# Multi-head attention with residual, then a routed sixteen-expert feed-forward layer

A Trainium2 kernel in raw Bass, and a series of changes to it. Each change is traced through the code, then its result is given.

Attention runs over 8 batches of 4 head groups. For each group the tensor engine forms 16 `score_q` products, whose row maxima the vector engine takes, and 16 `score_k` products, which the scalar engine exponentiates into `probs` and `weigh_values` multiplies with the values into `ps_ctx`. The query and key projections are split into high and low parts, stored in `q_rows` and `k_rows` and loaded by group into `q_aug` and `k_aug`; from row `SHIFT_ROW` on, `q_aug` takes the shift found from the maxima and `k_aug` holds -1.0. Four PSUM banks rotate among the maxima scores, projections and transposes under `wait_bank`, and three more hold the `score_k` products. A feed-forward phase then normalises, gates and runs 17 networks per batch, and the order between engines inside a phase is kept by hand-placed semaphore waits.

## The inputs

The reference program's inputs, by name, type and shape:

~~~text
L0_attn_embeddings: float32 [8, 512, 128]
L0_attn_w_qkv: float32 [128, 384]
L0_ffn_gate_w: float32 [16, 128]
L0_ffn_expert_bias: float32 [16]
L0_ffn_w_gate: float32 [16, 128, 128]
L0_ffn_w_up: float32 [16, 128, 128]
L0_ffn_w_down: float32 [16, 128, 128]
L0_ffn_shared_gate_w: float32 [128, 128]
L0_ffn_shared_up_w: float32 [128, 128]
L0_ffn_shared_down_w: float32 [128, 128]
~~~

## The kernel

This version passes the check below. Parts that the changes do not touch are left out, as marked.

~~~python
import math
from contextlib import ExitStack
import concourse.bass as bass
from concourse import mybir
F32 = mybir.dt.float32
F32R = mybir.dt.float32r
ALU = mybir.AluOpType
ACT = mybir.ActivationFunctionType
AX_X = mybir.AxisListType.X
P = 128
BATCHES, SEQ, HIDDEN = 8, 512, 128
HEADS, HEAD = 16, 8
TILES = SEQ // P
GROUP = 4
GROUPS = HEADS // GROUP
UNITS = BATCHES * GROUPS
PAIR = 2
ROWS = 32
SHIFT_ROW = 3 * HEAD
AHEAD = 2
UNIT = TILES * GROUP
SCORES = GROUPS * UNIT
TURN = 56
SCORE_SLOT = [i % 3 if i < TURN else (TURN - i) % 3 for i in range(SCORES)]
BANKS = 4
WINDOW = 3
WEIGH_AFTER = [11, 14, 20, 23, 26, 29, 32, 35, 41, 44, 47, 50, 56, 59, 62, SCORES + 2]
MAX_AFTER = [2, 20, 32, 50]
QK_AFTER = [5, 8]
V_AFTER = 17
CONTEXT_AFTER = [38, 53]
X1_AFTER, GATE_AFTER, COMBINE_AFTER = 41, 47, 56
# ... lines 33 to 52 left out
USES = bank_uses()
BANK = {use: n % BANKS for n, use in enumerate(USES)}
# ... lines 55 to 79 left out
V_COLUMN = [j * ROWS // PAIR for j in range(PAIR)]
EXPERTS, TOP_K = 16, 8
NETS = EXPERTS + 1
ROUTE_SCALE = 2.826
EPS = 1e-5
STRUCK = -3e38
DMA = 16
ATT_SCALE = 1.0 / math.sqrt(HIDDEN)
def slot_user_before(i):
    j = i - 1
    while SCORE_SLOT[j % SCORES] != SCORE_SLOT[i]:
        j -= 1
    return j
def q_head_tile(i):
    return (i + 2) % GROUP, i // GROUP % TILES
def slot_loads(times):
    return DMA * 2 * times
def build(nc, x, xT, w_qkv, w_nets, w_downs, gate_wT, expert_bias, out):
    q_rows = nc.dram_tensor("q_rows", [HEADS, ROWS, SEQ], F32).ap()
    k_rows = nc.dram_tensor("k_rows", [HEADS, ROWS, SEQ], F32).ap()
    shift_rows = nc.dram_tensor("shift_rows", [2, GROUP * TILES, P], F32).ap()
    combine_rows = nc.dram_tensor("combine_rows", [EXPERTS, SEQ], F32).ap()
    x_tiles = x.rearrange("b (t p) d -> p (b t) d", p=P)
    out_tiles = out.rearrange("b (t p) d -> p (b t) d", p=P)
    with ExitStack() as whole:
        def keep(name, shape, dt=F32):
            return whole.enter_context(nc.sbuf_tensor(name, shape, dt))
# ... lines 107 to 116 left out
class RouteState:
    def __init__(self, nc, ctx, combine_rows):
        def sb(name, shape, dt=F32):
            return ctx.enter_context(nc.sbuf_tensor(name, shape, dt))
        def sem(name):
            return ctx.enter_context(nc.semaphore(name))
        self.combine_rows = combine_rows
        self.x1 = sb("x1", [P, TILES, HIDDEN])
        self.x1T = sb("x1T", [P, SEQ])
        self.x1T_high = sb("x1T_high", [P, SEQ], F32R)
        self.x1T_low = sb("x1T_low", [P, SEQ], F32R)
        self.stats = sb("stats", [P, 2, TILES, 6])
        self.moments = sb("moments", [P, 2, TILES, 2])
        self.shifted = sb("shifted", [P, 2, TILES])
        self.scale = sb("scale", [P, 2, TILES])
        self.minus_half = sb("minus_half", [P, TILES])
        self.epsilon = sb("epsilon", [P, TILES])
        self.ones = sb("ones", [P, SEQ])
        self.gate_w = sb("gate_w", [P, EXPERTS])
        self.bias = sb("bias", [P, EXPERTS])
        self.decay = sb("decay", [P, TILES, EXPERTS])
        self.decay1 = sb("decay1", [P, TILES, EXPERTS])
        self.score = sb("score", [P, TILES, EXPERTS])
        self.select = sb("select", [P, TILES, EXPERTS])
        self.top = sb("top", [P, TILES, TOP_K])
        self.struck = sb("struck", [P, TILES, EXPERTS])
        self.chosen = sb("chosen", [P, TILES, EXPERTS])
        self.picked = sb("picked", [P, TILES, EXPERTS])
        self.total = sb("total", [P, TILES])
        self.inverse = sb("inverse_total", [P, TILES])
        self.combine = sb("combine", [P, TILES, EXPERTS])
        self.combine_T = sb("combine_T", [EXPERTS, SEQ])
        self.weights = sb("weights", [P, EXPERTS, SEQ])
        self.consts_set = sem("consts_set")
        self.consts_loaded = sem("consts_loaded")
        self.downs_loaded = sem("downs_loaded")
        self.moments_ready = [sem("moments_in"), sem("moments_out")]
        self.shifted_ready = [sem("shifted_in"), sem("shifted_out")]
        self.scale_ready = [sem("scale_in"), sem("scale_out")]
        self.x1_ready = sem("x1_ready")
        self.x1_kept = sem("x1_kept")
        self.x1_turned = sem("x1_turned")
        self.x1T_ready = sem("x1T_ready")
        self.x1T_highs = sem("x1T_highs")
        self.x1T_split = sem("x1T_split")
        self.gates_ready = sem("gates_ready")
        self.decayed = sem("decayed")
        self.combine_ready = sem("combine_ready")
        self.combine_turned = sem("combine_turned")
        self.combine_copied = sem("combine_copied")
        self.combine_written = sem("combine_written")
        self.weights_loaded = [sem(f"weights_loaded{i}") for i in range(4)]
class ContextState:
    def __init__(self, nc, ctx):
        self.context_T = ctx.enter_context(nc.sbuf_tensor("context_T", [P, PAIR, SEQ], F32))
        self.inverse = ctx.enter_context(nc.sbuf_tensor("inverse", [P, PAIR, TILES, GROUP], F32))
        self.context = ctx.enter_context(nc.sbuf_tensor("context", [P, TILES, PAIR, GROUP, HEAD], F32))
        self.ps_turned = ctx.enter_context(nc.psum_tensor("ps_turned", [P, SEQ], F32))
        self.copied = ctx.enter_context(nc.semaphore("context_copied"))
        self.turned = ctx.enter_context(nc.semaphore("context_turned"))
        self.ready = ctx.enter_context(nc.semaphore("context_ready"))
        self.added = ctx.enter_context(nc.semaphore("context_added"))
def turn_context(pe, c, ident, pair, odd, dst):
    pe.wait_ge(c.copied, pair + 1)
    for t in range(TILES):
        last = pe.transpose(dst[:, t * P:(t + 1) * P], c.context_T[:, odd, t * P:(t + 1) * P], ident[:])
    last.then_inc(c.turned, 1)
def normalise_context(dve, c, pair, wait_added, src):
    turned = src[:].rearrange("p (t h c) -> p t h c", t=TILES, h=GROUP)
    dve.wait_ge(c.turned, pair + 1)
    for j, at in enumerate(V_COLUMN):
        dve.reciprocal(c.inverse[:, j], turned[:, :, :, at + HEAD])
    dve.drain()
    if wait_added:
        dve.wait_ge(c.added, pair)
    for j, at in enumerate(V_COLUMN):
        last = dve.tensor_tensor(c.context[:, :, j], turned[:, :, :, at:at + HEAD],
                                 c.inverse[:, j].unsqueeze(3).to_broadcast([P, TILES, GROUP, HEAD]),
                                 ALU.mult)
    last.then_inc(c.ready, 1)
def add_context(pool, c, stream, pair, b, second):
    pool.wait_ge(c.ready, pair + 1)
    n = PAIR * GROUP * HEAD
    cols = stream[:, bass.ds(b * TILES, TILES), second * n:(second + 1) * n]
    pool.tensor_tensor(cols, cols, c.context[:].rearrange("p t j h e -> p t (j h e)"),
                       ALU.add).then_inc(c.added, 1)
def take_moments(dve, r, tile, i):
    for t in range(TILES):
        dve.bn_stats(r.stats[:, i, t, :], tile(t))
    dve.drain()
    for t in range(TILES):
        last = dve.bn_aggr(r.moments[:, i, t, :], r.stats[:, i, t, :])
    last.then_inc(r.moments_ready[i], 1)
def take_scale(pool, r, b, i):
# ... lines 211 to 214 left out
    pool.tensor_tensor(r.scale[:, i, :], r.shifted[:, i, :], r.minus_half[:], ALU.pow
                       ).then_inc(r.scale_ready[i], 1)
def normalise(dve, r, dst, tile, b, i, done):
    dve.wait_ge(r.scale_ready[i], b + 1)
    for t in range(TILES):
        last = dve.tensor_scalar(dst[:, t, :], tile(t), r.moments[:, i, t, 0:1], r.scale[:, i, t:t + 1],
                                 ALU.subtract, ALU.mult)
    last.then_inc(done, 1)
def stream_tile(stream, b):
    return lambda t: stream[:, bass.ds(b * TILES + t, 1), :].rearrange("p o d -> p (o d)")
def normalise_stream(dve, r, stream, b, first):
    if not first:
        dve.wait_ge(r.x1_turned, b)
        dve.wait_ge(r.x1_kept, b)
    normalise(dve, r, r.x1, stream_tile(stream, b), b, 0, r.x1_ready)
def keep_x1(pool, r, stream, b):
    pool.wait_ge(r.x1_ready, b + 1)
    pool.tensor_tensor(stream[:, bass.ds(b * TILES, TILES), :], r.x1[:],
                       r.ones[:].rearrange("p (t d) -> p t d", t=TILES), ALU.mult).then_inc(r.x1_kept, 1)
def turn_x1(pe, r, ident, dst, b):
    pe.wait_ge(r.x1_ready, b + 1)
    for t in range(TILES):
        last = pe.transpose(dst[:, t * P:(t + 1) * P], r.x1[:, t, :], ident[:])
    last.then_inc(r.x1_turned, 1)
def copy_x1T(act, r, src, b, first):
    act.wait_ge(r.x1_turned, b + 1)
    if not first:
        act.wait_ge(r.x1T_split, b)
        act.wait_ge(r.gates_ready, b)
    act.copy(r.x1T[:], src[:]).then_inc(r.x1T_ready, 1)
def round_x1T(act, r):
    act.copy(r.x1T_high[:], r.x1T[:]).then_inc(r.x1T_highs, 1)
def split_x1T(dve, r, b):
    dve.wait_ge(r.x1T_highs, b + 1)
    dve.tensor_tensor(r.x1T_low[:], r.x1T[:], r.x1T_high[:].bitcast(F32), ALU.subtract
                      ).then_inc(r.x1T_split, 1)
def gate(pe, r, dst, b):
    pe.wait_ge(r.x1T_ready, b + 1)
    for t in range(TILES):
        last = pe.matmul(dst[:, t * EXPERTS:(t + 1) * EXPERTS], r.x1T[:, t * P:(t + 1) * P],
                         r.gate_w[:], start=True, stop=True)
    last.then_inc(r.gates_ready, 1)
def decay_gates(act, r, src, b):
    act.wait_ge(r.gates_ready, b + 1)
    act.activation(r.decay[:].rearrange("p t e -> p (t e)"), src[:, 0:TILES * EXPERTS], ACT.Exp,
                   scale=-1.0).then_inc(r.decayed, 1)
def select_experts(dve, r, b, part):
    if part == 0:
        dve.wait_ge(r.decayed, b + 1)
# ... lines 264 to 277 left out
    if part == 2:
# ... lines 279 to 286 left out
        dve.scalar_tensor_tensor(out=r.combine[:], in0=r.picked[:], scalar=ROUTE_SCALE,
                                 in1=r.inverse[:].unsqueeze(2).to_broadcast([P, TILES, EXPERTS]),
                                 op0=ALU.mult, op1=ALU.mult).then_inc(r.combine_ready, 1)
def turn_combine(pe, r, ident, dst, b):
    pe.wait_ge(r.combine_ready, b + 1)
    for t in range(TILES):
        last = pe.transpose(dst[0:EXPERTS, t * P:(t + 1) * P], r.combine[:, t, :], ident[:])
    last.then_inc(r.combine_turned, 1)
def copy_combine(act, r, src, b, first):
    act.wait_ge(r.combine_turned, b + 1)
    if not first:
        for loaded in r.weights_loaded:
            act.wait_ge(loaded, DMA * b)
    act.copy(r.combine_T[:], src[0:EXPERTS, :]).then_inc(r.combine_copied, 1)
def write_combine(sp, r, b):
    sp.wait_ge(r.combine_copied, b + 1)
    sp.dma_start(r.combine_rows, r.combine_T[:]).then_inc(r.combine_written, DMA)
    sp.wait_ge(r.combine_written, DMA * (b + 1))
def load_weights(sp, r, i):
    sp.dma_start(r.weights[:, 4 * i:4 * i + 4, :],
                 r.combine_rows[4 * i:4 * i + 4, :].unsqueeze(0).to_broadcast([P, 4, SEQ])
                 ).then_inc(r.weights_loaded[i], DMA)
def attention(nc, r, c, stream, nets_high, nets_low, nets_down, ident, x_tiles, xT, w_qkv,
              w_nets, w_downs, gate_wT, expert_bias, q_rows, k_rows, shift_rows):
    with ExitStack() as ctx:
        def sb(name, shape, dt=F32):
            return ctx.enter_context(nc.sbuf_tensor(name, shape, dt))
        def psum(name, shape):
            return ctx.enter_context(nc.psum_tensor(name, shape, F32))
        def sem(name):
            return ctx.enter_context(nc.semaphore(name))
# ... lines 318 to 328 left out
        shift_raw = sb("shift_raw", [GROUP * TILES, P])
        shift = sb("shift", [GROUP * TILES, 2, P], F32R)
        net_raw = sb("net_raw", [P, 2 * P])
        ps_bank = [psum(f"ps_bank{i}", [P, SEQ]) for i in range(BANKS - 1)] + [c.ps_turned]
        ps_k = [psum(f"ps_k{i}", [P, SEQ]) for i in range(3)]
        ps_ctx = psum("ps_ctx", [P, SEQ])
        def bank(*use):
            return ps_bank[BANK[use]]
        xT_loaded = sem("xT_loaded")
        w_loaded = sem("w_loaded")
        stream_loaded = sem("stream_loaded")
        pads_set = sem("pads_set")
        v_pads_set = sem("v_pads_set")
        pads_written = sem("pads_written")
        ident_zeroed = sem("ident_zeroed")
# ... lines 344 to 369 left out
        def _(sp):
            def load_xT(column):
                sp.dma_start(xT_sb[:], xT[:, bass.ds(column, SEQ)]).then_inc(xT_loaded, DMA)
            def load_slot(g):
                sp.dma_start(k_aug[:, g, :].bitcast(F32),
# ... lines 375 to 379 left out
            def write_rows(b):
                def write(rows, part, i, r):
                    sp.dma_start(rows[:, r * HEAD:(r + 1) * HEAD, :], part[:, i, :].bitcast(F32)
                                 ).then_inc(rows_written, DMA)
# ... lines 384 to 403 left out
            def body(b, first=False, last=False):
                for g in range(GROUPS):
                    u = GROUPS * b + g
                    if g == 0 and not last:
                        column = (b + 1) * SEQ
                        if not first:
                            column = sp.snap(column)
                        sp.wait_ge(v_projected, b + 1)
                        load_xT(column)
                    if not last or g == 0:
                        if not (first and g == 0):
                            sp.wait_ge(scores_k, UNIT * u)
                        if g > 0:
                            sp.wait_ge(rows_written, 6 * DMA * (b + 2))
                        load_slot((g + 3) % GROUPS)
                    if not last or g < GROUPS - 1:
                        spread_shift(u + 1, (g + 1) % GROUPS)
                    if g == 0 and not last:
                        sp.wait_ge(slot_loaded[3], slot_loads(b + 1))
                        write_rows(b + 1)
            load_xT(0)
            sp.dma_start(w_sb[:], w_qkv).then_inc(w_loaded, DMA)
            sp.wait_ge(pads_set, 2)
            sp.dma_start(q_rows[:, SHIFT_ROW:ROWS, :], q_aug[:, 0, :].bitcast(F32)).then_inc(pads_written, DMA)
            sp.dma_start(k_rows[:, SHIFT_ROW:ROWS, :], k_aug[:, 0, :].bitcast(F32)).then_inc(pads_written, DMA)
            write_rows(0)
            sp.wait_ge(pads_written, 2 * DMA)
# ... lines 431 to 451 left out
        def _(pool):
            def place_v(u, g):
                at = V_COLUMN[g % PAIR]
                pool.tensor_tensor(v_ones[:, g, :, :, at:at + HEAD],
                                   v_stage[:, :, g * GROUP * HEAD:(g + 1) * GROUP * HEAD]
                                   .rearrange("p t (h e) -> p t h e", h=GROUP),
                                   r.ones[:, 0:HIDDEN].rearrange("p (t h e) -> p t h e", t=TILES, h=GROUP),
                                   ALU.mult).then_inc(v_placed, 1)
            def split_shift(u):
                pool.wait_ge(shift_staged, u + 1)
                pool.wait_ge(shift_written, DMA * u)
                pool.tensor_tensor(shift[:, 0, :], shift_raw[:], r.ones[0:GROUP * TILES, 0:P], ALU.mult
# ... lines 464 to 475 left out
            def load_net(e):
                pool.dma_start(net_raw[:], w_nets[:, bass.ds(e * 2 * P, 2 * P)]).then_inc(net_loaded, DMA)
            def split_net(e):
                high = nets_high[:, bass.ds(e, 1), :, :].rearrange("p a b c -> p (a b c)")
                low = nets_low[:, bass.ds(e, 1), :, :].rearrange("p a b c -> p (a b c)")
                pool.wait_ge(net_loaded, DMA * (e + 1))
                pool.tensor_tensor(high, net_raw[:], r.ones[:, 0:2 * P], ALU.mult).then_inc(net_high, 1)
                pool.wait_ge(net_high, e + 1)
                pool.tensor_tensor(low, net_raw[:], high.bitcast(F32), ALU.subtract).then_inc(net_split, 1)
                pool.wait_ge(net_split, e + 1)
            def body(b, first=False, last=False):
                for g in range(GROUPS):
                    u = GROUPS * b + g
                    if not (last and g == GROUPS - 1):
                        split_shift(u + 1)
                    if not (first and g == 0) and not (last and g > 0):
                        pool.wait_ge(context_step, 4 * u)
                        pool.wait_ge(v_staged, b + 1 if g == 0 else b + 2)
                        place_v(u + 3, (g + 3) % GROUPS)
                    if g == 0 and not last:
                        split_qk(b + 1, 0)
                        split_qk(b + 1, 1)
                    if last and g == 2:
                        take_scale(pool, r, 0, 0)
                        keep_x1(pool, r, stream, 0)
                    if g == 2 and not first:
                        add_context(pool, c, stream, 2 * b - 1, b - 1, 1)
                    if g == 3:
                        add_context(pool, c, stream, 2 * b, b, 0)
                    if first and g > 0:
                        split_net(g - 1)
                        load_net(g)
                    elif not first and not last and g in (1, 3):
                        split_net(2 * b + 1 + g // 2)
                        load_net(2 * b + 2 + g // 2)
                    elif last and g < 2:
                        split_net(NETS - 2 + g)
                        if g == 0:
                            load_net(NETS - 1)
# ... lines 515 to 520 left out
            for g in range(GROUPS):
                at = V_COLUMN[g % PAIR] + HEAD
                pool.memset(v_ones[:, g, :, :, at:at + 1], 1.0).then_inc(v_pads_set, 1)
            pool.memset(r.ones[:], 1.0).then_inc(r.consts_set, 1)
            pool.memset(r.minus_half[:], -0.5).then_inc(r.consts_set, 1)
# ... lines 526 to 538 left out
        def _(act):
            def copy_context(pair, odd, first):
                act.wait_ge(context_step, 4 * PAIR * (pair + 1))
                if not first:
                    act.wait_ge(c.turned, pair - 1)
                act.copy(c.context_T[:, odd, :], ps_ctx[:]).then_inc(c.copied, 1)
            def stage_shift(u, src):
                act.wait_ge(maxima_turned, u + 1)
                act.wait_ge(shift_split, u)
                act.copy(shift_raw[:], src[0:GROUP * TILES, 0:P]).then_inc(shift_staged, 1)
            def first_shift(src):
                act.wait_ge(maxima_turned, 1)
                act.copy(shift_raw[:], src[0:GROUP * TILES, 0:P]).then_inc(shift_staged, 1)
                act.copy(shift[:, 0, :], src[0:GROUP * TILES, 0:P]).then_inc(shift_high, 1)
            def stage_qk(b, i, src):
                act.wait_ge(qk_projected, 2 * b + i + 1)
                act.wait_ge(qk_split, 2 * (b - 1) + i + 1)
                act.copy(qk_raw[:, i, :], src[:]).then_inc(qk_staged, 1)
            def first_qk(i, src):
                act.wait_ge(qk_projected, i + 1)
                act.copy(qk_raw[:, i, :], src[:]).then_inc(qk_staged, 1)
                act.copy(qk_high[:, i, :], src[:]).then_inc(qk_highs, 1)
            def stage_v(b, src, first):
                act.wait_ge(v_projected, b + 1)
                if not first:
                    act.wait_ge(v_placed, GROUPS * b)
                act.copy(v_stage[:].rearrange("p t d -> p (t d)"), src[:]).then_inc(v_staged, 1)
            def body(b, first=False, last=False):
                for g in range(GROUPS):
                    u = GROUPS * b + g
                    for t in range(TILES):
                        for h in range(GROUP):
                            i = UNIT * g + 4 * t + h
                            if h == 0 and not (first and g == 0):
                                act.wait_ge(context_step, TILES * (u - 1) + t + 1)
                            act.wait_ge(scores_k, SCORES * b + i + 1)
                            act.activation(probs[:, t, h, :], ps_k[SCORE_SLOT[i]][:], ACT.Exp,
                                           scale=ATT_SCALE).then_inc(exp_done, 1)
                            if i == 2 and not first:
                                copy_context(2 * b - 1, 1, False)
                            if i == 35:
                                copy_context(2 * b, 0, first)
                            if i == QK_AFTER[0] and not last:
                                stage_qk(b + 1, 0, bank("qk", 0))
                            if i == QK_AFTER[1] and not last:
                                stage_qk(b + 1, 1, bank("qk", 1))
                            if i == V_AFTER and not last:
                                stage_v(b + 1, bank("v", 0), False)
                            if i == MAX_AFTER[g] and not (last and g == GROUPS - 1):
                                stage_shift(u + 1, bank("max", g))
                            if i == X1_AFTER and last:
                                copy_x1T(act, r, bank("x1", 0), 0, True)
                            if i == X1_AFTER + 1 and last:
                                act.wait_ge(r.x1T_ready, 1)
                                round_x1T(act, r)
                            if i == GATE_AFTER and last:
                                decay_gates(act, r, bank("gate", 0), 0)
                            if i == COMBINE_AFTER and last:
                                copy_combine(act, r, bank("combine", 0), 0, True)
# ... lines 598 to 607 left out
        def _(dve):
            def take_maximum(u, b, i, parity, wait_turned):
                if wait_turned:
                    dve.wait_ge(maxima_turned, u - 1)
                dve.wait_ge(scores_q, SCORES * b + i + 1)
                h, t = q_head_tile(i)
                dve.tensor_reduce(maxima[:, parity, TILES * h + t:TILES * h + t + 1],
                                  bank("q", (i - UNIT * AHEAD) % SCORES)[:],
                                  AX_X, ALU.max).then_inc(scores_q_used, 1)
            def first_shift_low():
                dve.wait_ge(shift_high, 1)
# ... lines 619 to 624 left out
            def body(b, first=False, last=False):
                for g in range(GROUPS):
                    u = GROUPS * b + g
                    maxima_of_next = not last or g < AHEAD
                    for i in range(UNIT):
                        if maxima_of_next:
                            take_maximum(u + AHEAD, b, UNIT * (g + AHEAD) + i, g % 2, i == 0)
                        at = UNIT * g + i
                        if at == 32 and last:
                            take_moments(dve, r, stream_tile(stream, 0), 0)
                            normalise_stream(dve, r, stream, 0, True)
                        if at == CONTEXT_AFTER[0] and not first:
                            normalise_context(dve, c, 2 * b - 1, True, bank("context", 0))
                        if at == CONTEXT_AFTER[1]:
                            normalise_context(dve, c, 2 * b, not first, bank("context", 1))
                        if at == X1_AFTER + 1 and last:
                            split_x1T(dve, r, 0)
                        if at == GATE_AFTER + 1 and last:
                            for part in range(3):
                                select_experts(dve, r, 0, part)
            dve.memset(k_aug[:, 0, :].bitcast(F32), -1.0).then_inc(pads_set, 1)
            dve.memset(q_aug[:, 0, :].bitcast(F32), 0.0).then_inc(pads_set, 1)
            first_qk_low(0)
            first_qk_low(1)
# ... lines 649 to 658 left out
        def _(pe):
            def score_q(i):
                g = i // UNIT
                h, t = q_head_tile(i)
                rows = slice(h * ROWS, (h + 1) * ROWS)
                return pe.matmul(bank("q", (i - UNIT * AHEAD) % SCORES)[:], q_aug[rows, g, t * P:(t + 1) * P],
                                 k_aug[rows, g, :], start=True, stop=True).then_inc(scores_q, 1)
            def score_k(i):
                g, t, h = i // UNIT, i // 4 % 4, i % 4
                rows = slice(h * ROWS, (h + 1) * ROWS)
                return pe.matmul(ps_k[SCORE_SLOT[i]][:], k_aug[rows, g, t * P:(t + 1) * P], q_aug[rows, g, :],
                                 start=True, stop=True).then_inc(scores_k, 1)
            def weigh_values(u, g, t, pairs_before):
                pe.wait_ge(exp_done, UNIT * u + GROUP * (t + 1))
                opens = t == 0 and g % PAIR == 0
                closes = t == TILES - 1 and g % PAIR == PAIR - 1
                if t == 0:
                    pe.wait_ge(v_placed, u + 1)
                    if opens and pairs_before is not None:
                        pe.wait_ge(c.copied, pairs_before)
                for h in range(GROUP):
                    last = pe.matmul(ps_ctx[32 * h:32 * (h + 1), :], v_ones[:, g, t, h, :],
                                     probs[:, t, h, :], start=opens, stop=closes)
                last.then_inc(context_step, 1)
            def wait_bank(use, b, first=False, last=False, ahead=False):
                user = bank_user_before(use, first, last, ahead)
                if user is None:
                    return
                (what, n), ago = user
                b = b - ago
                if what == "q":
                    pe.wait_ge(scores_q_used, SCORES * b + n + UNIT * AHEAD + 1)
                if what == "max":
                    pe.wait_ge(shift_staged, GROUPS * b + n + 2)
                if what == "context":
                    pe.wait_ge(c.ready, 2 * b + n)
                if what == "qk":
                    pe.wait_ge(qk_staged, 2 * (b + 1) + n + 1)
                if what == "v":
                    pe.wait_ge(v_staged, b + 2)
                if what == "x1":
                    pe.wait_ge(r.x1T_ready, 1)
                if what == "gate":
                    pe.wait_ge(r.decayed, 1)
                if what == "combine":
                    pe.wait_ge(r.combine_copied, 1)
            def turn_maxima(u, parity, dst):
                pe.wait_ge(scores_q_used, UNIT * (u + 1))
                pe.transpose(dst[0:GROUP * TILES, 0:P], maxima[:, parity, :], ident[:]
                             ).then_inc(maxima_turned, 1)
            def project_qk(i, dst):
                pe.matmul(dst[:], w_sb[:, i * HIDDEN:(i + 1) * HIDDEN], xT_sb[:],
                          start=True, stop=True).then_inc(qk_projected, 1)
            def project_v(dst):
                for t in range(TILES):
                    last = pe.matmul(dst[:, t * P:(t + 1) * P], xT_sb[:, t * P:(t + 1) * P],
                                     w_sb[:, 2 * HIDDEN:3 * HIDDEN], start=True, stop=True)
                last.then_inc(v_projected, 1)
            def body(b, first=False, last=False):
                for g in range(GROUPS):
                    u = GROUPS * b + g
                    maxima_of_next = not last or g < AHEAD
                    g_next = (g + AHEAD) % GROUPS
                    for i in range(UNIT * g, UNIT * (g + 1)):
                        if i == UNIT * g:
                            pe.wait_ge(shift_loaded, GROUP * DMA * (u + 1))
                        before = slot_user_before(i)
                        if not first or before >= 0:
                            pe.wait_ge(exp_done, SCORES * b + before + 1)
                        score_k(i)
                        if maxima_of_next:
                            if i == UNIT * g:
                                pe.wait_ge(slot_loaded[g_next], slot_loads(b + 1 + (g + AHEAD) // GROUPS))
                            wait_bank(("q", i), b, first, last)
                            score_q((i + UNIT * AHEAD) % SCORES)
                        if i in QK_AFTER and not last:
                            part = QK_AFTER.index(i)
                            wait_bank(("qk", part), b, first, last)
                            pe.wait_ge(xT_loaded, DMA * (b + 2))
                            project_qk(part, bank("qk", part))
                        if i == V_AFTER and not last:
                            wait_bank(("v", 0), b, first, last)
                            project_v(bank("v", 0))
                        if i == X1_AFTER and last:
                            wait_bank(("x1", 0), b, first, last)
                            turn_x1(pe, r, ident, bank("x1", 0), 0)
                        if i == CONTEXT_AFTER[0] and not first:
                            wait_bank(("context", 0), b, first, last)
                            turn_context(pe, c, ident, 2 * b - 1, 1, bank("context", 0))
                        if i == CONTEXT_AFTER[1]:
                            wait_bank(("context", 1), b, first, last)
                            turn_context(pe, c, ident, 2 * b, 0, bank("context", 1))
                        if i == GATE_AFTER and last:
                            wait_bank(("gate", 0), b, first, last)
                            pe.wait_ge(r.consts_loaded, 2 * DMA)
                            gate(pe, r, bank("gate", 0), 0)
                        if i == COMBINE_AFTER and last:
                            wait_bank(("combine", 0), b, first, last)
                            turn_combine(pe, r, ident, bank("combine", 0), 0)
                        if i + SCORES == WEIGH_AFTER[-1] and not first:
                            weigh_values(GROUPS * b - 1, GROUPS - 1, TILES - 1, None)
                        if i in WEIGH_AFTER:
                            of, t = divmod(WEIGH_AFTER.index(i), TILES)
                            weigh_values(GROUPS * b + of, of, t, None if first and of < PAIR else 2 * b + of // PAIR)
                        if i == MAX_AFTER[g] and not (last and g == GROUPS - 1):
                            wait_bank(("max", g), b, first, last)
                            turn_maxima(u + 1, (g + 1) % 2, bank("max", g))
            pe.wait_ge(xT_loaded, DMA)
            pe.wait_ge(w_loaded, DMA)
            project_qk(0, c.ps_turned)
            project_qk(1, ps_ctx)
            project_v(ps_k[0])
            for u in range(AHEAD):
                pe.wait_ge(slot_loaded[u], slot_loads(1))
                for i in range(UNIT * u, UNIT * (u + 1)):
                    wait_bank(("q", i + UNIT * AHEAD), -1, ahead=True)
                    score_q(i)
                    if i == UNIT + 2:
                        wait_bank(("max", GROUPS - 1), -1, ahead=True)
                        pe.wait_ge(ident_set, 1)
                        turn_maxima(0, 0, bank("max", GROUPS - 1))
            body(0, first=True)
            with pe.Fori(1, BATCHES - 1) as b:
                body(b)
            body(BATCHES - 1, last=True)
            weigh_values(UNITS - 1, GROUPS - 1, TILES - 1, None)
def feed_forward(nc, r, c, stream, nets_high, nets_low, nets_down, ident, out_tiles):
    STEPS = NETS + 1
    LAG = 4
    UP_RING = 3
    RING = 6
    LAST = NETS - 1
    def before(s, ring):
        n = s - ring
        while n < 0 and n + STEPS > LAST:
            n -= ring
        return (0, n) if n >= 0 else (-1, n + STEPS)
    with ExitStack() as ctx:
        def sb(name, shape, dt=F32):
            return ctx.enter_context(nc.sbuf_tensor(name, shape, dt))
        def psum(name, shape):
            return ctx.enter_context(nc.psum_tensor(name, shape, F32))
        def sem(name):
            return ctx.enter_context(nc.semaphore(name))
# ... lines 803 to 826 left out
        COPY_Y, TURN_Y, SUM_Y, LN_OUT = 3, 5, 6, 13
# ... lines 828 to 833 left out
            def body(b, first=False, last=False):
                if not first:
                    store(b - 1)
                if not last:
                    write_combine(sp, r, b + 1)
                    for i in range(4):
                        sp.wait_ge(hidden_done, EXPERTS * b + 4 * (i + 1))
                        load_weights(sp, r, i)
# ... lines 842 to 848 left out
        def _(pool):
            def body(b, first=False, last=False):
                for s in range(STEPS):
                    if 1 <= s <= LAST:
                        e = s - 1
                        if e % 4 == 0:
                            pool.wait_ge(r.weights_loaded[e // 4], DMA * (b + 1))
                        pool.wait_ge(gated_done, NETS * b + s + 1)
                        db, n = before(s, RING)
                        if not (first and db < 0):
                            pool.wait_ge(down_done, NETS * (b + db) + n + 1)
                        pool.tensor_tensor(hidden[:, s % RING, :], gated[:, s % UP_RING, :], r.weights[:, e, :],
                                           ALU.mult).then_inc(hidden_done, 1)
                    if s == LN_IN and not last:
                        take_scale(pool, r, b + 1, 0)
                    if s == LN_IN + 2 and not last:
                        keep_x1(pool, r, stream, b + 1)
                    if s == SUM_Y + 1 and not first:
                        take_scale(pool, r, b - 1, 1)
# ... lines 868 to 874 left out
        def _(act):
            def copy_y(b):
                act.wait_ge(down_done, NETS * (b + 1))
                act.copy(yT[:], ps_y[:]).then_inc(y_copied, 1)
            def body(b, first=False, last=False):
                for s in range(STEPS):
                    if s <= LAST:
                        act.wait_ge(gate_ready, NETS * b + s + 1)
                        db, n = before(s, UP_RING)
                        if not (first and db < 0):
                            act.wait_ge(gated_done, NETS * (b + db) + n + 1)
                        act.activation(silu[:, s % UP_RING, :], ps_gate[s % 2][:], ACT.Silu).then_inc(silu_done, 1)
                    if s == STEPS - 1 and not last:
                        act.wait_ge(up_ready, NETS * (b + 1))
                        if not first:
                            act.wait_ge(stored, DMA * b)
                        round_x1T(act, r)
                    if s == COPY_Y and not first:
                        copy_y(b - 1)
                    if s == COPY_X1T and not last:
                        copy_x1T(act, r, ps_route, b + 1, False)
                    if s == COPY_COMBINE and not last:
                        copy_combine(act, r, ps_route, b + 1, False)
                    if s == GATE + 1 and not last:
                        decay_gates(act, r, ps_route, b + 1)
            body(0, first=True)
            with act.Fori(1, BATCHES - 1) as b:
                body(b)
            body(BATCHES - 1, last=True)
            copy_y(BATCHES - 1)
        @block.vector
        def _(dve):
            def sum_y(b):
                dve.wait_ge(y_turned, b + 1)
                dve.wait_ge(r.x1_kept, b + 1)
                dve.tensor_tensor(y_sum[:], ps_out[:].rearrange("p (t d) -> p t d", t=TILES),
                                  stream[:, bass.ds(b * TILES, TILES), :], ALU.add).then_inc(y_summed, 1)
                dve.drain()
                take_moments(dve, r, lambda t: y_sum[:, t, :], 1)
            def finish(b):
                normalise(dve, r, result, lambda t: y_sum[:, t, :], b, 1, result_ready)
            def gate_up(b, s, first):
# ... lines 917 to 923 left out
                else:
# ... lines 925 to 927 left out
                    dst = gated[:, s % UP_RING, :]
                dve.tensor_tensor(dst, silu[:, s % UP_RING, :], ps_up[s % UP_RING][:], ALU.mult).then_inc(gated_done, 1)
            def body(b, first=False, last=False):
                for s in range(STEPS):
                    if s <= LAST:
                        gate_up(b, s, first)
                    if s == STEPS - 1 and not last:
                        split_x1T(dve, r, b + 1)
                    if s == LN_IN - 1 and not last:
                        take_moments(dve, r, stream_tile(stream, b + 1), 0)
                    if s == LN_IN + 1 and not last:
                        normalise_stream(dve, r, stream, b + 1, False)
                    if s in (ROUTE, ROUTE + 2, ROUTE + 4) and not last:
                        select_experts(dve, r, b + 1, (s - ROUTE) // 2)
                    if s == SUM_Y and not first:
                        sum_y(b - 1)
                    if s == LN_OUT and not first:
                        finish(b - 1)
            normalise_context(dve, c, 2 * BATCHES - 1, True, c.ps_turned)
            body(0, first=True)
            with dve.Fori(1, BATCHES - 1) as b:
                body(b)
            body(BATCHES - 1, last=True)
            sum_y(BATCHES - 1)
            dve.wait_ge(stored, DMA * (BATCHES - 1))
            finish(BATCHES - 1)
        @block.tensor
        def _(pe):
            def gate_up(b, s, first):
# ... lines 957 to 959 left out
                if not (first and db < 0):
                    pe.wait_ge(silu_done, NETS * (b + db) + n + 1)
                def low_weights(j, dst):
                    pe.matmul(dst[:], nets_low[:, s, j, :], r.x1T_high[:], start=True, stop=False)
                def high_weights(j, dst, x, stop):
                    return pe.matmul(dst[:], nets_high[:, s, j, :], x[:], start=False, stop=stop)
                ps_g, ps_u = ps_gate[s % 2], ps_up[s % UP_RING]
# ... lines 967 to 993 left out
            def body(b, first=False, last=False):
                for s in range(STEPS):
                    if s <= LAST:
                        gate_up(b, s, first)
                    if s >= LAG:
                        down(b, s - LAG, first)
                    elif s < LAG - 1 and not first:
                        down(b - 1, s + STEPS - LAG, False)
                    if s == TURN_X1 and not last:
                        pe.wait_ge(r.combine_copied, b + 1)
                        turn_x1(pe, r, ident, ps_route, b + 1)
                    if s == TURN_Y and not first:
                        turn_y(b - 1)
                    if s == GATE and not last:
                        gate(pe, r, ps_route, b + 1)
                    if s == TURN_COMBINE and not last:
                        turn_combine(pe, r, ident, ps_route, b + 1)
# ... lines 1011 to 1019 left out
def kernel(**inputs):
# ... lines 1021 to 1023 left out
    def array(name):
        return np.asarray(inputs[name])
# ... lines 1026 to 1040 left out
    args = [nc.dram_tensor(name, a.shape, mybir.dt.from_np(a.dtype), kind="ExternalInput").ap()
            for name, a in arrays.items()]
    out = nc.dram_tensor("out", x.shape, F32, kind="ExternalOutput").ap()
# ... lines 1044 to 1047 left out
~~~

## The check

Each version is built for the chip and then run in the instruction-level simulator with its race detector on. The run must end, and the outputs must be finite and agree with the reference within bounds. A version can fail by a data race (a PSUM bank conflict among them), a semaphore race, a deadlock, NaN or inf, wrong values, a read of memory that it has not written, or a refusal by the build. The simulator fills memory that was never written with NaN and refuses most reads of bytes that still belong to an earlier tile.

## Change 1, to the kernel above

~~~diff
--- before.py
+++ after.py
@@ -763,6 +763,15 @@
                         if i == MAX_AFTER[g] and not (last and g == GROUPS - 1):
                             wait_bank(("max", g), b, first, last)
                             turn_maxima(u + 1, (g + 1) % 2, bank("max", g))
+            def busy_with_pads(dst):
+                pe.matmul(dst[:], k_aug[:, 0, 0:P], q_aug[:, 0, :], start=True, stop=True)
+            def busy_with_weights(dst):
+                pe.matmul(dst[:, 0:3 * HIDDEN], w_sb[:, 0:HIDDEN], w_sb[:], start=True, stop=True)
+            def busy_with_rows(dst):
+                pe.matmul(dst[:], qk_high[:, 0, 0:P], qk_high[:, 1, :], start=True, stop=True)
+            pe.wait_ge(pads_set, 2)
+            for n in range(7):
+                busy_with_pads(ps_k[1 + n % 2])
             pe.wait_ge(xT_loaded, DMA)
             pe.wait_ge(w_loaded, DMA)
             project_qk(0, c.ps_turned)
@@ -773,10 +782,13 @@
                 for i in range(UNIT * u, UNIT * (u + 1)):
                     wait_bank(("q", i + UNIT * AHEAD), -1, ahead=True)
                     score_q(i)
+                    busy_with_rows(ps_k[1 + i % 2])
                     if i == UNIT + 2:
                         wait_bank(("max", GROUPS - 1), -1, ahead=True)
                         pe.wait_ge(ident_set, 1)
                         turn_maxima(0, 0, bank("max", GROUPS - 1))
+            for n in range(4):
+                busy_with_rows(ps_k[1 + n % 2])
             body(0, first=True)
             with pe.Fori(1, BATCHES - 1) as b:
                 body(b)
~~~

The change has the tensor engine issue extra matmuls on `k_aug`, `q_aug` and `qk_high` into `ps_k[1]` and `ps_k[2]` before and between the first `score_q` calls. Two things are to be checked: whether each added matmul reads operands already written and not yet being overwritten by `load_slot` or `split_qk`, and whether nothing needs the contents of `ps_k[1]` and `ps_k[2]` when they are written.

The vector engine's two memsets of group 0 of `k_aug` and `q_aug` each add 1 to `pads_set`, and `pe.wait_ge(pads_set, 2)` precedes the seven `busy_with_pads`. What `load_slot` later brings into group 0 is batch 0's projections, which leave PSUM through `first_qk` behind `act.wait_ge(qk_projected, i + 1)`. `project_qk(0, c.ps_turned)` stands after the seven, and the Trainium skill, page "TensorE: Matmul & The Clock Gate", has matmuls start and complete in program order, so those reads are over. `first_qk` also writes `qk_high`; the tensor engine reads it behind `slot_loaded[u]` at 32, when projections made from it are already in the slot. Batch 1's split takes what `stage_qk` copies after `qk_projected` reaches 3 and 4, from `project_qk` at i = 5 and 8 of `body(0)`, behind every added matmul.

The opening's other products go to `c.ps_turned`, `ps_ctx`, `ps_k[0]` and the `ps_bank` tensors. The exponentials read `ps_k[1]` and `ps_k[2]` once `scores_k` reaches 2 and 3, counts only `score_k` raises, and it rewrites all 512 columns with `start=True`. Both places hold.

Verdict: it passes the check.

Result: the version passed the check.

## Change 2, on top of change 1

~~~diff
--- before.py
+++ after.py
@@ -767,8 +767,8 @@
                 pe.matmul(dst[:], k_aug[:, 0, 0:P], q_aug[:, 0, :], start=True, stop=True)
             def busy_with_weights(dst):
                 pe.matmul(dst[:, 0:3 * HIDDEN], w_sb[:, 0:HIDDEN], w_sb[:], start=True, stop=True)
-            def busy_with_rows(dst):
-                pe.matmul(dst[:], qk_high[:, 0, 0:P], qk_high[:, 1, :], start=True, stop=True)
+            def busy_with_rows(g, dst):
+                pe.matmul(dst[:], k_aug[:, g, 0:P], q_aug[:, g, :], start=True, stop=True)
             pe.wait_ge(pads_set, 2)
             for n in range(7):
                 busy_with_pads(ps_k[1 + n % 2])
@@ -782,13 +782,11 @@
                 for i in range(UNIT * u, UNIT * (u + 1)):
                     wait_bank(("q", i + UNIT * AHEAD), -1, ahead=True)
                     score_q(i)
-                    busy_with_rows(ps_k[1 + i % 2])
+                    busy_with_rows(u, ps_k[1 + i % 2])
                     if i == UNIT + 2:
                         wait_bank(("max", GROUPS - 1), -1, ahead=True)
                         pe.wait_ge(ident_set, 1)
                         turn_maxima(0, 0, bank("max", GROUPS - 1))
-            for n in range(4):
-                busy_with_rows(ps_k[1 + n % 2])
             body(0, first=True)
             with pe.Fori(1, BATCHES - 1) as b:
                 body(b)
~~~

The change makes `busy_with_rows` read `k_aug` and `q_aug` of the group being scored instead of `qk_high`, and drops the four calls before `body(0, first=True)`. Two things are to be checked: whether `slot_loaded[u]` covers every row of the group that `busy_with_rows` reads, and whether no `spread_shift` or `load_slot` transfer can write that group before the last such read.

`load_slot(g)` addresses `k_aug[:, g, :]`, all 128 partitions, and `slot_loads(1)` is `DMA * 2 * 1` = 32, two complete transfers of 16. The wait on `slot_loaded[u]` opens each turn of the `u` loop. Behind it the sixteen `score_q` calls of the turn read both buffers in the four row blocks 0-31 to 96-127, which together are the 128 rows that `busy_with_rows(u, ...)` reads. The wait covers them.

Unit 0's shift starts from `turn_maxima(0, 0, ...)` at i = `UNIT + 2` = 18, and `first_shift` waits for `maxima_turned` 1. The opening's reads of group 0 end at i = 15, and matmuls complete in program order, so they are finished by then. Unit 1's maxima are turned at i = `MAX_AFTER[0]` = 2 of `body(0)`, after the opening's last group 1 read at i = 31. `load_slot` returns to group 0 at g = 1 and to group 1 at g = 2 of `body(0)`, behind `scores_k` 16 and 32, which count `score_k` calls issued later. With the four trailing calls gone, no added read of group 0 stands after i = 18.

Verdict: it passes the check.

Result: the version passed the check.

## Change 3, on top of change 2

~~~diff
--- before.py
+++ after.py
@@ -777,6 +777,8 @@
             project_qk(0, c.ps_turned)
             project_qk(1, ps_ctx)
             project_v(ps_k[0])
+            for n in range(9):
+                busy_with_weights(ps_k[1 + n % 2])
             for u in range(AHEAD):
                 pe.wait_ge(slot_loaded[u], slot_loads(1))
                 for i in range(UNIT * u, UNIT * (u + 1)):
@@ -787,6 +789,8 @@
                         wait_bank(("max", GROUPS - 1), -1, ahead=True)
                         pe.wait_ge(ident_set, 1)
                         turn_maxima(0, 0, bank("max", GROUPS - 1))
+            for n in range(4):
+                busy_with_rows(0, ps_k[1 + n % 2])
             body(0, first=True)
             with pe.Fori(1, BATCHES - 1) as b:
                 body(b)
~~~

The change adds nine `busy_with_weights` matmuls after `project_v` and four `busy_with_rows(0, ...)` matmuls just before `body(0, first=True)`. Two things are to be checked: whether `w_sb` is loaded and `ps_k[1]` and `ps_k[2]` are free when `busy_with_weights` runs, and whether no transfer that follows `turn_maxima(0, ...)` can write `q_aug[:, 0, :]` while the four `busy_with_rows` matmuls read it.

`sp.dma_start(w_sb[:], w_qkv)` adds 16 to `w_loaded`, and `pe.wait_ge(w_loaded, DMA)` precedes `project_qk(0, c.ps_turned)`, hence the nine new matmuls. The projections go to `c.ps_turned`, `ps_ctx` and `ps_k[0]`, and `ps_k[1]` and `ps_k[2]` are first read after `scores_k` counts `score_k` products. This place holds.

The shift is a maximum per query, and `k_aug`'s pad rows are set to -1.0, so the shift rows belong in `q_aug`. `body` on the SP queue calls `spread_shift(u + 1, ...)`, for units 1 on; unit 0's four transfers, 64 counts of `shift_loaded`, are issued ahead of it. Their data is released by `turn_maxima(0, 0, ...)` at i = 18, through `first_shift`. From there to the end of the loop the tensor engine's waits are those in `wait_bank`, `ident_set` and `scores_q_used`; none is on `shift_loaded`. Its wait, `GROUP * DMA * (u + 1)` = 64, comes inside `body(0)`.

So `busy_with_rows(0, ps_k[1])` reads all 128 rows of `q_aug[:, 0, :]`, row 24 on included, unordered against the transfer into them. On a chip the product is discarded by `score_k`, so no output would change, but the read is a data race.

Verdict: it fails with a data race.

Result: the version failed with a data race.

~~~text
RaceCondition: Single-core race (core 0)
READ(q_aug) without proper synchronization with prior op WRITE(q_aug) that updates shift_loaded to 16, but this READ only waited on shift_loaded >= 0. The prior op is SDMA packets on HWDGE queue of SP (qSPDynamicHW) engines 0,1 (#24 on engine 0).
Prior Instruction I-85 :  SP DMACopy wait:S[shift_written]>=16 out=[dt.float32@q_aug_set+49152:[[2048, 2], [1, 512]]] in=[dt.float32@shift_rows_set:[[2048, 2], [1, 512]]] queue=qSPDynamicHW mode=Copy oob_is_err=True cce_op=AluOpType.bypass single_packet=False ant_dge_precooked=True  update:S[shift_loaded]+=16
[cut]
~~~

## Change 4, on top of change 2

~~~diff
--- before.py
+++ after.py
@@ -777,12 +777,13 @@
             project_qk(0, c.ps_turned)
             project_qk(1, ps_ctx)
             project_v(ps_k[0])
+            for n in range(9):
+                busy_with_weights(ps_k[1 + n % 2])
             for u in range(AHEAD):
                 pe.wait_ge(slot_loaded[u], slot_loads(1))
                 for i in range(UNIT * u, UNIT * (u + 1)):
                     wait_bank(("q", i + UNIT * AHEAD), -1, ahead=True)
                     score_q(i)
-                    busy_with_rows(u, ps_k[1 + i % 2])
                     if i == UNIT + 2:
                         wait_bank(("max", GROUPS - 1), -1, ahead=True)
                         pe.wait_ge(ident_set, 1)
~~~

The change adds nine `busy_with_weights` matmuls after `project_v` and removes the `busy_with_rows` matmul after each `score_q` in the opening loop. Two things are to be checked: whether `w_sb` is fully loaded and left unwritten while `busy_with_weights` reads it, and whether `ps_k[1]` and `ps_k[2]` hold nothing still needed when it writes their first `3 * HIDDEN` columns.

One transfer, `sp.dma_start(w_sb[:], w_qkv)`, fills all of `w_sb` and adds 16 to `w_loaded`. `pe.wait_ge(w_loaded, DMA)` demands the full 16 and stands before `project_qk(0, c.ps_turned)`, so the nine `busy_with_weights` after `project_v` read landed data. The weights must also stay: `project_qk` and `project_v` read `w_sb` again in the bodies of batches 0 to 6, behind `xT_loaded` and no new `w_loaded` count. The per-batch input transfer goes to `xT_sb`. So the buffer is complete and unchanged under these reads.

At that point the projections sit in `c.ps_turned`, `ps_ctx` and `ps_k[0]`, and `ps_k[1]` and `ps_k[2]` hold only discarded products of `busy_with_pads`. The nine write columns 0 to 383, on the same engine whose matmuls complete in program order. `score_k(1)` and `score_k(2)` then rewrite all 512 columns with `start=True`, and the exponentials read them after `scores_k` reaches 2 and 3. The removed `busy_with_rows` carried no `then_inc`, so the counts behind `turn_maxima` and `body(0)` are unaffected.

Verdict: it passes the check.

Result: the version passed the check.

## Change 5, on top of change 1

~~~diff
--- before.py
+++ after.py
@@ -777,6 +777,8 @@
             project_qk(0, c.ps_turned)
             project_qk(1, ps_ctx)
             project_v(ps_k[0])
+            for n in range(9):
+                busy_with_weights(ps_k[1 + n % 2])
             for u in range(AHEAD):
                 pe.wait_ge(slot_loaded[u], slot_loads(1))
                 for i in range(UNIT * u, UNIT * (u + 1)):
@@ -787,8 +789,6 @@
                         wait_bank(("max", GROUPS - 1), -1, ahead=True)
                         pe.wait_ge(ident_set, 1)
                         turn_maxima(0, 0, bank("max", GROUPS - 1))
-            for n in range(4):
-                busy_with_rows(ps_k[1 + n % 2])
             body(0, first=True)
             with pe.Fori(1, BATCHES - 1) as b:
                 body(b)
~~~

The change adds nine `busy_with_weights` matmuls after `project_v` and removes the four `busy_with_rows` matmuls before `body(0, first=True)`. Two things are to be checked: whether the waits already made on `w_loaded` cover all of `w_sb` that `busy_with_weights` reads, and whether its writes to `ps_k[1]` and `ps_k[2]` meet no reader and no pending data before `score_k` uses those buffers.

`w_sb` is filled by a single transfer, `sp.dma_start(w_sb[:], w_qkv).then_inc(w_loaded, DMA)`. The tensor engine passes `pe.wait_ge(w_loaded, DMA)`, the full count of 16, before `project_qk(0, c.ps_turned)`, and the nine new matmuls come after `project_v(ps_k[0])`. `busy_with_weights` reads `w_sb[:, 0:HIDDEN]` and `w_sb[:]`, both inside what that transfer landed. Later `project_qk` calls in `body` read the same weights with no new wait on `w_loaded`, so they have to remain in place. The wait covers the reads.

The nine alternate between `ps_k[1]` and `ps_k[2]`, writing columns 0 to 383; `project_v` has its result in `ps_k[0]`, and the two `project_qk` results are in `c.ps_turned` and `ps_ctx`. The seven pad products in `ps_k[1]` and `ps_k[2]` are discarded, and so are the loop's `busy_with_rows` products, all from one engine whose matmuls complete in program order. The first readers are the exponentials of i = 1 and 2, behind `scores_k` 2 and 3. `score_k` raises those after rewriting 512 columns with `start=True`. The four removed matmuls raised no semaphore, so `body(0, first=True)` meets the same counts.

Verdict: it passes the check.

Result: the version passed the check.
